# A change to a kernel

A Trainium2 kernel in raw Bass. Each change is traced through the code before it is run; then its result is given, and at the end why.

## The inputs

From the reference program:

~~~python
kernel_name = 'mk_flamingo_gated_d4_seqx_r4_7f4ec8'
~~~

The reference program's inputs, by name, type and shape:

~~~text
x: float32 [4, 512, 256]
ctx_1024: float32 [4, 1601, 256]
mask_Bx1x1xS2_if1: int32 [4, 1, 1, 1601]
g_xattn: float32 [4]
g_ffn: float32 [4]
L0_xattn_Wq: float32 [256, 256]
L0_xattn_bq: float32 [256]
L0_xattn_Wk: float32 [256, 256]
L0_xattn_bk: float32 [256]
L0_xattn_Wv: float32 [256, 256]
L0_xattn_bv: float32 [256]
L0_xattn_Wo: float32 [256, 256]
L0_xattn_bo: float32 [256]
L0_ffn_weight: float32 [256, 256]
L1_xattn_Wq: float32 [256, 256]
L1_xattn_bq: float32 [256]
L1_xattn_Wk: float32 [256, 256]
L1_xattn_bk: float32 [256]
L1_xattn_Wv: float32 [256, 256]
L1_xattn_bv: float32 [256]
L1_xattn_Wo: float32 [256, 256]
L1_xattn_bo: float32 [256]
L1_ffn_gate_w: float32 [8, 256]
L1_ffn_w1: float32 [8, 256, 1024]
L1_ffn_b1: float32 [8, 1024]
L1_ffn_w2: float32 [8, 1024, 256]
L1_ffn_b2: float32 [8, 256]
L2_xattn_Wq: float32 [256, 256]
L2_xattn_bq: float32 [256]
L2_xattn_Wk: float32 [256, 256]
L2_xattn_bk: float32 [256]
L2_xattn_Wv: float32 [256, 256]
L2_xattn_bv: float32 [256]
L2_xattn_Wo: float32 [256, 256]
L2_xattn_bo: float32 [256]
L2_ffn_wg: float32 [256, 8]
L2_ffn_w1: float32 [8, 256, 1024]
L2_ffn_b1: float32 [8, 1024]
L2_ffn_w2: float32 [8, 1024, 256]
L2_ffn_b2: float32 [8, 256]
L3_xattn_Wq: float32 [256, 256]
L3_xattn_bq: float32 [256]
L3_xattn_Wk: float32 [256, 256]
L3_xattn_bk: float32 [256]
L3_xattn_Wv: float32 [256, 256]
L3_xattn_bv: float32 [256]
L3_xattn_Wo: float32 [256, 256]
L3_xattn_bo: float32 [256]
L3_ffn_gate_wi: float32 [256, 1024]
L3_ffn_gate_bi: float32 [1024]
L3_ffn_gate_wo: float32 [1024, 256]
L3_ffn_gate_bo: float32 [256]
L3_ffn_exp_wi: float32 [8, 256, 1024]
L3_ffn_exp_bi: float32 [8, 1024]
L3_ffn_exp_wo: float32 [8, 1024, 256]
L3_ffn_exp_bo: float32 [8, 256]
~~~

## The kernel

This version passes the check below. Parts that the changes do not touch are left out, as marked.

~~~python
from contextlib import ExitStack
from dataclasses import dataclass
import numpy as np
import concourse.bass as bass
import concourse.mybir as mybir
F32, BF16, I32 = mybir.dt.float32, mybir.dt.bfloat16, mybir.dt.int32
U32 = mybir.dt.uint32
ALU, ACT, AX = mybir.AluOpType, mybir.ActivationFunctionType, mybir.AxisListType
B, T, D, S2 = 4, 512, 256, 1601
N = B * T
H, HD = 16, 16
NE, FF = 8, 1024
P = 128
TT = T // P
NT = N // P
DC = D // P
FC = FF // P
KT = -(-S2 // P)
# ... lines 19 to 22 left out
CHUNKS = [(c, min(512, S2 - c)) for c in range(0, S2, 512)]
DMA = 16
class Signal:
    def __init__(self, kn, name, step):
        self.sem = kn.ctx.enter_context(kn.nc.semaphore(name))
        self.step, self.base = step, 0
    def at(self, n):
        return self.base + n * self.step
    def close(self, n):
        self.base += n * self.step
class Kernel:
    def __init__(self, nc, ctx):
        self.nc, self.ctx = nc, ctx
        self.n_names, self.semas = 0, {}
        self.own = {}
    def sbuf(self, ctx, name, shape, dt=F32):
        self.n_names += 1
        return ctx.enter_context(self.nc.sbuf_tensor(f"{name}_{self.n_names}", shape, dt))
    def psum(self, ctx, name, shape, dt=F32):
        self.n_names += 1
        return ctx.enter_context(self.nc.psum_tensor(f"{name}_{self.n_names}", shape, dt))
    def sema(self, name, step=1):
        if name not in self.semas:
            self.semas[name] = Signal(self, name, step)
        return self.semas[name]
    def settle(self, eng, name, instruction):
        own = self.sema(name)
        instruction.then_inc(own.sem, 1)
        own.close(1)
        eng.wait_ge(own.sem, own.base)
        return own.base
    def fence(self, *ends):
        nc = self.nc
        for sem, value in ends:
# ... lines 57 to 78 left out
    dve, (_, n_pow, n_x, n_turned, n_kept) = kn.nc.vector, norm_signals(kn, of)
# ... lines 80 to 87 left out
    pe, (_, _, n_x, n_turned, n_kept) = kn.nc.tensor, norm_signals(kn, of)
# ... lines 89 to 98 left out
    act, (_, _, _, n_turned, n_kept) = kn.nc.scalar, norm_signals(kn, of)
# ... lines 100 to 104 left out
def norm_close(kn, of):
    for s, n in zip(norm_signals(kn, of), (1, 1, NT, NT, NT)):
# ... lines 107 to 113 stand in the diff
        self.vb = sb("p_vb", [P, 2, 4, D])
        if in_parts:
            self.ks = sb("p_ks", [P, self.RING, 3, 512], BF16)
        if rope is not None:
# ... lines 118 to 135 stand in the diff
                    s += 1
                c["end"] = s
                self.chunks.append(c)
                part.append(c)
            self.parts.append(part)
        self.n, self.n_keys = s, k
        self.keys = [x for c in self.chunks for x in c["keys"]]
        self.loaded = 0
    def ended(self, part):
        return self.parts[part][-1]["end"]
    def keys_of(self, part):
        return [x for c in self.parts[part] for x in c["keys"]]
def prepare_weights_sp(kn, p):
    sp, p_w = kn.nc.sync, kn.sema("p_w", DMA)
    sp.dma_start(p.wk[:], p.w["wk"].rearrange("(c p) n -> p c n", p=P)).then_inc(p_w.sem, DMA)
    sp.dma_start(p.bk[:], p.w["bk"]).then_inc(p_w.sem, DMA)
    sp.dma_start(p.wv[:], p.w["wv"].rearrange("(c p) n -> p c n", p=P)).then_inc(p_w.sem, DMA)
# ... lines 153 to 157 left out
    sp, p_full = kn.nc.sync, kn.sema("p_full")
    for c in p.chunks[p.loaded:upto]:
        f, (c0, n) = c["i"] % 4, CHUNKS[c["n_c"]]
        arrived = kn.sema(f"p_ctx{f}", DMA)
# ... lines 162 to 166 left out
def prepare_sp(kn, p, part):
    sp = kn.nc.sync
    def store(x):
        split, kept = kn.sema("p_split_" + x["by"]), kn.sema(f"p_k{x['k'] % p.RING}", DMA)
        sp.wait_ge(split.sem, split.at(x["n"] + 1))
        c0, n = x["c0"], x["cols"]
        sp.dma_start(kn.dram["kready"][x["b"], :, P * x["j"]:P * x["j"] + P, c0:c0 + n].rearrange("a p k -> p a k"),
                     p.ks[:, x["k"] % p.RING, :, 0:n]).then_inc(kept.sem, DMA)
# ... lines 175 to 181 stand in the diff
                    store(held.pop(0))
    for x in held:
# ... lines 184 to 186 left out
    many = len(p.slots)
    pe.wait_ge(p_w.sem, p_w.at(3))
    for c in p.parts[part]:
        f, (c0, n) = c["i"] % 4, CHUNKS[c["n_c"]]
        arrived = kn.sema(f"p_ctx{f}", DMA)
# ... lines 192 to 208 left out
def prepare_act(kn, p, part):
    act, p_full, p_free, p_w = kn.nc.scalar, kn.sema("p_full"), kn.sema("p_free"), kn.sema("p_w", DMA)
    values = kn.dram["values"]
    many = len(p.slots)
    act.wait_ge(p_w.sem, p_w.at(3))
    for c in p.parts[part]:
        c0, n = CHUNKS[c["n_c"]]
        for x in c["keys"]:
# ... lines 217 to 219 left out
            act.wait_ge(p_full.sem, p_full.at(s + 1))
# ... lines 221 to 235 stand in the diff
        kept = kn.sema(f"p_v{f}", DMA)
        if c["i"] >= 2:
            act.wait_ge(kept.sem, kept.at(c["i"] // 2))
        for i, (t, s) in enumerate(c["values"]):
            act.wait_ge(p_full.sem, p_full.at(s + 1))
            act.copy(p.vb[0:KW[t], f, i, :], p.slots[s % many][0:KW[t], 0:D]).then_inc(p_free.sem, 1)
# ... lines 242 to 244 left out
def prepare_split(kn, p, pieces, eng, name):
    if not pieces:
        return
    own = name + "_own"
    p_free, done = kn.sema("p_free"), kn.sema("p_split_" + name)
    for x in pieces:
        if x["by"] != name:
            continue
        f, c0, n = x["k"] % p.RING, x["c0"], x["cols"]
        src = o = p.kf[:, f, 0:n]
        eng.wait_ge(p_free.sem, p_free.at(x["s"] + 1))
        if p.rope is not None:
# ... lines 257 to 263 stand in the diff
        split3(kn, eng, own, kn.cst["ones"][:, 0:1].to_broadcast([P, n]), o, src, [p.ks[:, f, k, 0:n] for k in range(3)],
               p.rope is None).then_inc(done.sem, 1)
def prepare_close(kn, p):
    n = len(p.chunks)
    for name, k in (("p_full", p.n), ("p_free", p.n), ("p_split_pool", p.splits["pool"]), ("p_split_dve", p.splits["dve"])):
        if p.in_parts or "split" not in name:
            kn.sema(name).close(k)
    kn.sema("p_w", DMA).close(3)
    if p.rope is not None:
        kn.sema("p_rope", DMA).close(1)
    for f in range(4):
        kn.sema(f"p_ctx{f}", DMA).close(n // 4)
    names = []
    for k in range(p.RING):
        many = len(range(k, p.n_keys, p.RING))
# ... lines 279 to 285 stand in the diff
    return [(kn.sema(n).sem, kn.sema(n).base) for n in names]
RUNS = ((0, 0, 3), (3, 1, 2), (5, 2, 1))
R_MASK = 16 * 6
R_MAX = R_MASK + 1
R_ALL = R_MAX + 3
HG = 4
NG = H // HG
QC = T // P
VW = HD + 1
VG = HG * VW + 32 - VW
# ... lines 296 to 301 stand in the diff
    b: int = 0
# ... lines 303 to 308 left out
    what: str = ""
# ... lines 310 to 315 stand in the diff
        self.set_of = {}
        self.units, self.count = [], {}
        self.lead = 8 if mask else 12
        self.lay_out()
    def next(self, name, by=1):
        n = self.count.get(name, 0)
        self.count[name] = n + by
        return n
    def add(self, kind, **f):
        u = Unit(kind, **f)
# ... lines 326 to 333 stand in the diff
            u.s = self.next("s")
        elif kind in ("max", "turn", "sum", "norm", "out", "bias"):
            u.m = self.next("m")
        if kind in ("pv", "turn", "sum", "norm", "take", "peak"):
            u.n = self.next(kind)
        self.units.append(u)
        return u
# ... lines 341 to 349 left out
    def project(self, b, engines, what):
        self.add("begin", b=b, what=what)
        for n_c in range(len(CHUNKS) if what != "q" else 0):
            for c in range(DC if "k" in what else 0):
                self.split("k", b, c, n_c, engines)
                yield
            c0, n = CHUNKS[n_c]
            for k in range(c0 // P, -(-(c0 + n) // P)) if "v" in what and not self.ready else ():
                self.add("v", b=b, k=k, j=n_c, last=k == -(-(c0 + n) // P) - 1)
                yield
            self.add("chunk", b=b, k=n_c, what=what)
        for c in range(DC if "q" in what else 0):
            self.split("q", b, c, 0, engines)
# ... lines 363 to 369 stand in the diff
    def chain(self, *gens):
        for g in gens:
            yield from g
    def normalise(self, g, b):
        self.add("sum", b=b, g=g)
        yield
        self.add("norm", b=b, g=g)
        yield
# ... lines 378 to 381 left out
    def attend(self, g, b, *work):
        given = [0] * len(work)
        for k in range(KT):
            for j in range(HG):
                self.add("s2", b=b, g=g, k=k, j=j)
                n = HG * k + j
                for a, (gen, steps, first, last) in enumerate(work):
                    while n >= first and given[a] * (last - first + 1) < steps * (n - first + 1):
                        given[a] += 1
                        next(gen, None)
            if self.late:
                self.add("pv", **self.late.pop())
            self.late.append(dict(b=b, g=g, k=k))
# ... lines 395 to 397 left out
    def lay_out(self):
        lead, self.late = self.lead, []
# ... lines 400 to 413 stand in the diff
        for n, _ in enumerate(self.maxima(0, 0)):
            if n % 2:
                next(v, None)
        for _ in v:
# ... lines 418 to 435 left out
        peaks = (self.chain(self.maxima(2, B - 1, lead), self.maxima(3, B - 1)), MAX_STEPS, 0, JOBS - 1)
# ... lines 437 to 442 left out
    def lay_out_ready(self):
# ... lines 444 to 453 left out
        for _ in self.maxima(0, 0):
# ... lines 455 to 458 left out
        peaks = (self.chain(self.maxima(1, 0), self.maxima(2, 0, 0, lead)), MAX_STEPS + lead, 0, JOBS - 1)
        last = ()
# ... lines 461 to 478 stand in the diff
        for u in reversed(self.units):
            if u.kind == kind and all(v == {"b": u.b, "g": u.g, "k": u.k, "j": u.j}[n] for n, v in f.items()):
                return u
        return None
def head_attention(kn, w, gate, scale, rope, mask, ready, setup):
    nc = kn.nc
    plan = Plan(rope is not None, mask is not None, ready)
    ctx = ExitStack()
    with ctx:
        sb = lambda name, shape, dt=F32: kn.sbuf(ctx, name, shape, dt)
        a = HeadBuffers()
        a.w, a.gate, a.scale, a.rope, a.mask, a.plan, a.ready = w, gate, scale, rope, mask, plan, ready
        a.setup = setup
        a.wq = sb("wq", [P, DC, D])
        if not ready:
            a.wk, a.wv = (sb(n, [P, DC, D]) for n in ("wk", "wv"))
            ctxb = sb("ctxb", [P, 2, DC, 512])
# ... lines 496 to 502 stand in the diff
        kf = sb("kf", [P, 2, 512])
        kr = sb("kr", [P, 2, 512])
        ks = sb("ks", [P, 2, 3, 512], BF16)
        a.kaug = sb("kaug", [P, NG, HG, S2], BF16)
        a.qaug = sb("qaug", [P, NG, HG, T], BF16)
        a.v = sb("v", [P, KT, NG, VG])
        a.vn = sb("vn", [P, KT, NG, HG, HD])
        a.e_t = sb("e_t", [P, 2, HG, T])
# ... lines 511 to 523 left out
            a.fill = sb("fill", [R_ALL - R_MASK, S2], BF16)
        else:
            a.ctx_at = [ctxb[:, 0, :, :], ctxb[:, 1, :, :], a.e_t[:, 1, 0:2, :], a.e_t[:, 1, 2:4, :]]
# ... lines 527 to 536 stand in the diff
        a.xn = a.ot[:].rearrange("p g (a d) -> p (g a) d", d=D)[:, 0:4, :]
# ... lines 538 to 542 left out
        sig = kn.sema
# ... lines 544 to 558 left out
    def __init__(self):
        self.dmas = {}
def head_dma_counts(a, name):
    a.dmas[name] = a.dmas.get(name, 0) + 1
    return a.dmas[name]
def head_sp(kn, a):
    nc, sp, w, plan = kn.nc, kn.nc.sync, a.w, a.plan
# ... lines 566 to 574 stand in the diff
    a.ctx_of, a.arrived, a.stored_of = {}, {}, {}
# ... lines 576 to 581 left out
        if u.kind in ("k", "v"):
            n_c = u.k if u.kind == "k" else u.j
            kv_units[u.b, n_c] = u
    def context(b, n_c, f):
        c0, n = CHUNKS[n_c]
        if ctx_until[f] is not None:
            sp.wait_ge(s_full.sem, s_full.at(ctx_until[f] + 1))
        sp.dma_start(a.ctx_at[f][:, :, 0:n],
                     w["ctxT"][b, :, c0:c0 + n].rearrange("(c p) n -> p c n", p=P)).then_inc(cd[f].sem, DMA)
        a.ctx_of[b, n_c] = (f, n_of(f"ctx{f}"))
        ctx_until[f] = kv_units[b, n_c].s
# ... lines 593 to 616 stand in the diff
                for n_c in range(2):
                    context(u.b, n_c, (n_c + 1) % 2)
            for by, n in set(a.arrived.values()):
                sp.wait_ge(sig(by, DMA).sem, sig(by, DMA).at(n))
# ... lines 621 to 623 left out
        elif u.kind in ("q", "k"):
            c0, n = CHUNKS[u.k] if u.kind == "k" else (0, T)
            dst = w["kparts"] if u.kind == "k" else w["qparts"]
            sp.wait_ge(split[u.by].sem, split[u.by].at(u.n + 1))
# ... lines 628 to 640 stand in the diff
                read = plan.find("s2", b=u.b - 1, g=u.g, k=KT - 1, j=HG - 1).s
# ... lines 642 to 663 left out
def head_ready_sp(kn, a, n_of):
    sp, w, plan, sig = kn.nc.sync, a.w, a.plan, kn.sema
    rope = a.rope is not None
    s_full, m_free, td, ld, rows, filled = sig("s_full"), sig("m_free"), sig("td", DMA), sig("ld", DMA), sig("rows", DMA), sig("filled")
# ... lines 668 to 677 stand in the diff
                     values[b, 0:KW[-1], KT - 1, :]).then_inc(vl.sem, DMA)
        n_of("vl")
        n_of("vl")
    for u in plan.units:
        if u.kind == "begin" and u.b == 0:
            for t, src in ((a.wq, row(w["wq"])), (a.bq, w["bq"])) + (((a.wqr, row(w["wqr"])), (a.bqr, w["bqr"])) if rope else ()):
# ... lines 684 to 690 stand in the diff
                sp.dma_start(t[r:r + h, :, :, :].rearrange("p g j n -> p (g j) n"),
                             a.fill[0:h, 0:n].rearrange("p (a n) -> p a n", a=1).to_broadcast([h, H, n])).then_inc(rows.sem, DMA)
                n_of("rows")
        elif u.kind == "loads":
# ... lines 695 to 713 stand in the diff
# ... lines 714 to 751 left out
def head_split(kn, a, u, eng, name):
    own = name + "_own"
    s_free, done = kn.sema("s_free"), kn.sema("split_" + name)
    stored = kn.sema(f"stored{u.f}", DMA)
    n = CHUNKS[u.k][1] if u.kind == "k" else T
# ... lines 757 to 768 stand in the diff
    before = a.stored_of[u.kind, u.b, u.k, u.j][1] - 1
    if before:
        eng.wait_ge(stored.sem, stored.at(before))
    split3(kn, eng, own, kn.cst["ones"][:, 0:1].to_broadcast([P, n]), o, src, [ks[:, k, 0:n] for k in range(3)],
           a.rope is None and not live).then_inc(done.sem, 1)
def head_pool(kn, a):
    pool, plan = kn.nc.gpsimd, a.plan
    filled, r_full, m_full, m_free = (kn.sema(n) for n in ("filled", "r_full", "m_full", "m_free"))
# ... lines 777 to 784 left out
    pool.memset(a.nm[:], 0.0).then_inc(filled.sem, 1)
    if not a.ready:
# ... lines 787 to 793 stand in the diff
# ... lines 794 to 803 left out
def head_dve(kn, a):
    dve, plan = kn.nc.vector, a.plan
    m_full, m_free, r_full, nm_full = (kn.sema(n) for n in ("m_full", "m_free", "r_full", "nm_full"))
    ld, td, filled, b_scaled = kn.sema("ld", DMA), kn.sema("td", DMA), kn.sema("filled"), kn.sema("b_scaled")
    bv_made, x_done = kn.sema("bv_made"), kn.sema("x_done")
    x, cst = kn.x, kn.cst
    units = lambda kind: [u for u in plan.units if u.kind == kind]
    turns, outs = units("turn"), units("out")
    ld_q = kn.sema("ld_q", DMA)
    if not a.ready:
        setup_dve(kn)
    else:
        dve.wait_ge(ld_q.sem, ld_q.at(a.dmas["ld_q"]))
# ... lines 817 to 819 left out
# ... lines 820 to 826 stand in the diff
                i = norm_tile_dve(kn, a.stats, n)
            norm_stats_dve(kn, "n", a.stats, i)
            dve.wait_ge(ld_q.sem, ld_q.at(a.dmas["ld_q"]))
            dve.tensor_scalar(a.bq[:], a.bq[:], a.scale, None, ALU.mult).then_inc(b_scaled.sem, 1)
# ... lines 831 to 833 left out
        elif u.kind == "bias":
            dve.wait_ge(ld.sem, ld.at(a.dmas["ld"]))
            for g in range(NG):
                i = dve.tensor_scalar(a.bvr[:, g, :], cst["ones"][:], a.bva[:, g:g + 1], None, ALU.mult)
            i.then_inc(bv_made.sem, 1)
# ... lines 839 to 844 stand in the diff
# ... lines 845 to 883 left out
def head_pe(kn, a):
    pe, plan, cst = kn.nc.tensor, a.plan, kn.cst
    s_full, s_free, m_full, m_free = (kn.sema(n) for n in ("s_full", "s_free", "m_full", "m_free"))
    pv_done, z_full, r_full, v_taken, nm_full = (kn.sema(n) for n in ("pv_done", "z_full", "r_full", "v_taken", "nm_full"))
    ld_k, ld, rows, td = (kn.sema(n, DMA) for n in ("ld_k", "ld", "rows", "td"))
    b_scaled, bv_made = kn.sema("b_scaled"), kn.sema("bv_made")
    rope = a.rope is not None
# ... lines 891 to 900 left out
        ident = kn.sema("ident", DMA)
        pe.wait_ge(ident.sem, ident.at(1))
        pe.wait_ge(ld_k.sem, ld_k.at(a.dmas["ld_k"]))
    for u in plan.units:
        if u.kind == "mask":
            mask_pe(kn, a)
        elif u.kind == "ln":
            ld_q = kn.sema("ld_q", DMA)
            if not a.ready:
                pe.wait_ge(s_free.sem, s_free.at(u.s))
# ... lines 911 to 917 stand in the diff
# ... lines 918 to 934 left out
            pe.wait_ge(ld.sem, ld.at(a.dmas["ld"]))
# ... lines 936 to 944 left out
                    pe.wait_ge(rows.sem, rows.at(a.dmas["rows"]))
# ... lines 946 to 961 left out
# ... lines 962 to 967 stand in the diff
# ... lines 968 to 1009 left out
def head_act(kn, a):
    act, plan = kn.nc.scalar, a.plan
    s_full, s_free, m_free, pv_done = (kn.sema(n) for n in ("s_full", "s_free", "m_free", "pv_done"))
    z_full, v_taken, b_scaled, filled = (kn.sema(n) for n in ("z_full", "v_taken", "b_scaled", "filled"))
    ld_k = kn.sema("ld_k", DMA)
# ... lines 1015 to 1031 stand in the diff
            bias = (a.bk,) if u.kind == "k" else ((a.bq, a.bqr) if rope else (a.bq,))
# ... lines 1033 to 1085 left out
        sb = lambda name, shape, dt=F32: kn.sbuf(ctx, name, shape, dt)
        a = WideBuffers()
        a.w, a.gate, a.scale = w, gate, 1.0 / D ** 0.5
        a.wq, a.wo = (sb(n, [P, DC, D]) for n in ("wq", "wo"))
        a.bq = sb("bq", [P, DC])
        a.bvb, a.bob = sb("bvb", [P, D]), sb("bob", [P, D])
# ... lines 1092 to 1094 left out
        a.e_t = sb("e_t", [P, 2, S2])
# ... lines 1096 to 1113 left out
    plan, t, y = [], 0, 0
# ... lines 1115 to 1137 left out
    a.plan, a.n_t = plan, t
    a.at = {p[:4]: p[4] for p in plan}
def wide_sp(kn, a):
    sp, w = kn.nc.sync, a.w
    ld = kn.sema("ld", DMA)
# ... lines 1143 to 1145 left out
        sp.dma_start(a.bq[:], w["bq"]).then_inc(ld.sem, DMA)
# ... lines 1147 to 1154 left out
        keys, values = kn.dram["keys"][b], kn.dram["values"][b]
# ... lines 1156 to 1160 left out
    ld, b_scaled, sc_full, peak, exped = (kn.sema("ld", DMA), kn.sema("b_scaled"), kn.sema("sc_full"),
                                          kn.sema("peak"), kn.sema("exped"))
# ... lines 1163 to 1166 left out
    for kind, b, qc, k0, n in a.plan:
        u, nth = qc % 2, b * QC + qc
# ... lines 1169 to 1191 left out
    pe, cst = kn.nc.tensor, kn.cst
    ld, b_scaled, sc_full, peak, exped = (kn.sema("ld", DMA), kn.sema("b_scaled"), kn.sema("sc_full"),
                                          kn.sema("peak"), kn.sema("exped"))
# ... lines 1195 to 1200 left out
    for kind, b, k, n_c, n in a.plan:
        nth = b * QC + k
# ... lines 1203 to 1255 left out
    for kind, b, k, n_c, n in a.plan:
        nth = b * QC + k
# ... lines 1258 to 1286 left out
QG = 4
QN = NT // QG
class QuantBuffers:
    pass
def quantised_linear(kn, weight, hadamard, gate, ahead, rope):
    ctx = ExitStack()
    with ctx:
        sb = lambda name, shape, dt=F32: kn.sbuf(ctx, name, shape, dt)
# ... lines 1295 to 1302 left out
        a.sc = sb("sc", [P, 2, 4, QG])
# ... lines 1304 to 1312 stand in the diff
        a.slots = [s[:] for s in a.t_slot + a.y_slot]
# ... lines 1314 to 1322 left out
        kn.sema("ld", DMA).close(2)
# ... lines 1324 to 1327 left out
def quant_sp(kn, a):
    sp, ld, zeroed = kn.nc.sync, kn.sema("ld", DMA), kn.sema("zeroed", DMA)
# ... lines 1330 to 1334 left out
    for part in range(len(a.p.parts)):
        prepare_sp(kn, a.p, part)
        for n in range(min(XTILES, 6 * part), min(XTILES, 6 * part + 6)):
# ... lines 1338 to 1347 stand in the diff
        pool.wait_ge(levels.sem, levels.at(i + 1))
        if i >= 2:
# ... lines 1350 to 1364 stand in the diff
    ld, wq_made, h_free, levels = kn.sema("ld", DMA), kn.sema("wq_made"), kn.sema("h_free"), kn.sema("levels")
# ... lines 1366 to 1402 left out
    split = lambda part: prepare_split(kn, a.p, a.p.keys_of(part), dve, "dve")
# ... lines 1404 to 1422 left out
    pe, cst = kn.nc.tensor, kn.cst
    ld, wq_made, xc_made, xq_made = kn.sema("ld", DMA), kn.sema("wq_made"), kn.sema("xc_made"), kn.sema("xq_made")
# ... lines 1425 to 1516 left out
def experts(kn, w, gate, kind, ahead):
    ctx = ExitStack()
    with ctx:
        sb = lambda name, shape, dt=F32: kn.sbuf(ctx, name, shape, dt)
        a = ExpertBuffers()
        a.w, a.gate, a.kind, a.gated = w, gate, kind, kind == "selu"
# ... lines 1523 to 1547 left out
        a.h_slot = [kn.psum(ctx, f"h{i}", [P, FC * P]) for i in range(2)]
        a.y_slot = [kn.psum(ctx, f"y{i}", [P, 512]) for i in range(2)]
# ... lines 1550 to 1556 stand in the diff
            a.next_stats = sb("next_stats", [P, NT, 6])
        a.xn_part = a.hT[:, 0, :, :].rearrange("p f n -> p (f n)").rearrange("p (g d) -> p g d", d=D)
        a.dmas = {}
# ... lines 1560 to 1577 left out
    a.dmas[name] = a.dmas.get(name, 0) + 1
# ... lines 1579 to 1582 left out
    sp, w = kn.nc.sync, a.w
# ... lines 1584 to 1611 left out
    def load(m):
        if m >= 2:
            sp.wait_ge(t_full.sem, t_full.at(m - 1))
        sp.dma_start(a.xt[:, m % 2, :], kn.dram["xs"][P * m:P * m + P, :]).then_inc(xl[m % 2].sem, DMA)
        expert_dma(a, f"xl{m % 2}")
    def store(m):
        sp.wait_ge(y_free.sem, y_free.at(a.first + m + 1))
        sp.dma_start(kn.dram["ys"][P * m:P * m + P, :], a.y[:, m % 2, :]).then_inc(yl[m % 2].sem, DMA)
        expert_dma(a, f"yl{m % 2}")
# ... lines 1621 to 1669 left out
    dve, cst, x, own = kn.nc.vector, kn.cst, kn.x, "dve_own"
    kind, K, KN = a.kind, a.K, a.K * NT
# ... lines 1672 to 1894 left out
def experts_act(kn, a):
# ... lines 1896 to 1938 left out
    if a.p:
# ... lines 1940 to 1958 stand in the diff
    dve.memset(cst["ones"][:], 1.0)
    dve.memset(cst["mhalf"][:], -0.5).then_inc(ready.sem, 1)
    dve.wait_ge(ident.sem, ident.at(1))
# ... lines 1962 to 1968 stand in the diff
    kn.settle(dve, own, dve.tensor_copy(off[:], a.mi[:]))
# ... lines 1970 to 1973 left out
    dve.tensor_copy(a.row, off[:]).then_inc(row_made.sem, 1)
# ... lines 1975 to 1981 stand in the diff
    sp.dma_start(kn.dram["maskrow"], a.row).then_inc(maskrow.sem, DMA)
def mask_pe(kn, a):
    pe, dg_made, live_full = kn.nc.tensor, kn.sema("dg_made"), kn.sema("live_full")
    pe.wait_ge(dg_made.sem, dg_made.at(1))
    pe.matmul(a.pv[:, 0:B], kn.cst["ones"][0:B, :], a.dg[:], start=True, stop=True).then_inc(live_full.sem, 1)
def setup_act(kn):
    act, gates, tanh = kn.nc.scalar, kn.sema("gates", DMA), kn.sema("tanh")
    act.wait_ge(gates.sem, gates.at(2))
    act.activation(kn.gates[:], kn.gates[:], ACT.Tanh).then_inc(tanh.sem, 1)
# ... lines 1991 to 1995 left out
def build(nc, a):
    with ExitStack() as ctx:
# ... lines 1998 to 2009 left out
        for layer in range(4):
# ... lines 2011 to 2014 left out
            ahead = dict(ctxT=a["ctxT"], **{n: a[f"L{layer + 1}_{n}"] for n in ("wk", "bk", "wv")}) if layer < 3 else None
            if layer == 0:
# ... lines 2017 to 2023 stand in the diff
            if layer == 0:
# ... lines 2025 to 2095 left out
~~~

## The check

Each version is built for the chip and then run in the instruction-level simulator with its race detector on. The run must end, and the outputs must be finite and agree with the reference within bounds. A version can fail by a data race, a semaphore race, a deadlock, NaN or inf, wrong values, a read of memory that it has not written, or a refusal by the build. The simulator fills memory that was never written with NaN and refuses most reads of bytes that still belong to an earlier tile.

## Change 1, to the kernel above

~~~diff
--- before.py
+++ after.py
@@ -107,7 +107,7 @@
         s.close(n)
 class Prepared:
     RING = 4
-    def __init__(self, kn, sb, w, slots, in_parts, rope, plan):
+    def __init__(self, kn, sb, w, slots, order, in_parts, rope, plan):
         self.w, self.slots, self.in_parts, self.rope = w, slots, in_parts, rope
         self.wk, self.wv, self.bk = sb("p_wk", [P, DC, D]), sb("p_wv", [P, DC, D]), sb("p_bk", [P, DC])
         self.at, self.kf = sb("p_ctx", [P, 4, DC, 512]), sb("p_kf", [P, self.RING, 512])
@@ -118,18 +118,23 @@
             self.kr = sb("p_kr", [P, self.RING, 512])
             self.turn = sb("p_turn", [P, 2, S2])
         self.chunks, self.splits, s, k = [], dict(pool=0, dve=0), 0, 0
+        self.swaps = [0] * self.RING
         self.parts = []
         for count, engines in plan:
             part = []
             for _ in range(count):
                 i = len(self.chunks)
-                b, n_c = divmod(i, len(CHUNKS))
+                nth, n_c = divmod(i, len(CHUNKS))
+                b = order[nth]
                 c0, n = CHUNKS[n_c]
                 c = dict(b=b, n_c=n_c, i=i, keys=[], values=[])
                 for j in range(DC):
-                    by = engines[k % len(engines)]
-                    c["keys"].append(dict(j=j, s=s, k=k, by=by, n=self.splits[by], b=b, c0=c0, cols=n))
-                    self.splits[by] += 1
+                    by = engines[k % len(engines)] if b in in_parts else ""
+                    c["keys"].append(dict(j=j, s=s, k=k, by=by, n=self.splits.get(by, 0), b=b, c0=c0, cols=n))
+                    if by:
+                        self.splits[by] += 1
+                        self.swaps[k % self.RING] += 1
+                    c["keys"][-1]["swap"] = self.swaps[k % self.RING]
                     s, k = s + 1, k + 1
                 for t in range(c0 // P, -(-(c0 + n) // P)):
                     c["values"].append((t, s))
@@ -175,7 +180,7 @@
     held = []
     for c in p.parts[part]:
         prepare_load_sp(kn, p, min(c["i"] + 4, len(p.chunks)))
-        if p.in_parts:
+        if c["b"] in p.in_parts:
             for x in c["keys"]:
                 held.append(x)
                 if len(held) > 2:
@@ -221,15 +226,15 @@
             if k >= p.RING:
                 act.wait_ge(kept.sem, kept.at(k // p.RING))
             i = act.activation(p.kf[:, f, 0:n], slot[:, 0:n], ACT.Identity, bias=p.bk[:, j:j + 1])
-            if p.in_parts and p.rope is None:
+            if x["by"] and p.rope is None:
                 i = act.activation(p.ks[:, f, 0, 0:n], slot[:, 0:n], ACT.Identity, bias=p.bk[:, j:j + 1])
             i.then_inc(p_free.sem, 1)
-            if p.rope is not None:
+            if x["by"] and p.rope is not None:
                 swapped = kn.sema(f"p_sw{f}", DMA)
                 act.wait_ge(p_free.sem, p_free.at(s + 1))
                 for r in (0, P // 2):
                     act.dma_start(p.kr[r:r + P // 2, f, 0:n], p.kf[P // 2 - r:P - r, f, 0:n]).then_inc(swapped.sem, DMA)
-            if not p.in_parts:
+            if not x["by"]:
                 act.wait_ge(p_free.sem, p_free.at(s + 1))
                 act.dma_start(kn.dram["keys"][c["b"], P * j:P * j + P, c0:c0 + n], p.kf[:, f, 0:n]).then_inc(kept.sem, DMA)
         f = c["i"] % 2
@@ -257,7 +262,7 @@
             swapped, p_rope = kn.sema(f"p_sw{f}", DMA), kn.sema("p_rope", DMA)
             o = p.kr[:, f, 0:n]
             eng.wait_ge(p_rope.sem, p_rope.at(1))
-            eng.wait_ge(swapped.sem, swapped.at(2 * (x["k"] // p.RING + 1)))
+            eng.wait_ge(swapped.sem, swapped.at(2 * x["swap"]))
             eng.tensor_tensor(src, src, p.turn[:, 0, c0:c0 + n], ALU.mult)
             kn.settle(eng, own, eng.tensor_tensor(o, o, p.turn[:, 1, c0:c0 + n], ALU.mult))
             kn.settle(eng, own, eng.tensor_tensor(src, src, o, ALU.add))
@@ -279,7 +284,7 @@
         kn.sema(f"p_k{k}", DMA).close(many)
         names.append(f"p_k{k}")
         if p.rope is not None:
-            kn.sema(f"p_sw{k}", DMA).close(2 * many)
+            kn.sema(f"p_sw{k}", DMA).close(2 * p.swaps[k])
     for k in range(2):
         kn.sema(f"p_v{k}", DMA).close(n // 2)
         names.append(f"p_v{k}")
@@ -296,6 +301,7 @@
 PIECE = 400
 JOBS = HG * KT
 MAX_STEPS = 2 * HG * QC + 2
+READY = (0, 1)
 @dataclass
 class Unit:
     kind: str
@@ -310,6 +316,7 @@
     by: str = ""
     f: int = 0
     last: bool = False
+    at: int = -1
 class Plan:
     def __init__(self, rope, mask, ready):
         self.rope, self.mask, self.ready = rope, mask, ready
@@ -326,8 +333,11 @@
         if kind == "ln":
             u.s = self.count.get("s", 0)
         if kind in ("q", "k"):
-            u.s = self.next("s", 2 if self.rope else 1)
+            if kind == "q" or not self.ready:
+                u.s = self.next("s", 2 if self.rope else 1)
             u.n = self.next("split_" + u.by)
+            if kind == "k" and self.ready:
+                u.at = self.next(f"kl{u.f}")
             u.before = self.set_of.get(u.f)
             self.set_of[u.f] = u
         elif kind in ("v", "s2"):
@@ -363,7 +373,7 @@
             yield
     def split(self, kind, b, c, n_c, engines):
         n = self.next("split")
-        self.add(kind, b=b, j=c, k=n_c, by=engines[n % len(engines)], f=n % (3 if n < 10 and not self.ready else 2))
+        self.add(kind, b=b, j=c, k=n_c, by=engines[n % len(engines)], f=n % (4 if n < 10 and not self.ready else 2))
     def then(self, kind, **f):
         self.add(kind, **f)
         yield
@@ -400,14 +410,16 @@
         if self.ready:
             self.lay_out_ready()
             return
-        for _ in self.project(0, ("pool", "dve"), "k"):
-            pass
+        self.add("mask")
+        for n, _ in enumerate(self.project(0, ("pool", "dve", "pool", "dve", "pool", "pool", "pool", "pool"), "k")):
+            if n == 3:
+                self.add("stats")
         self.add("ln")
         self.add("fetch", b=0, g=0, what="k", k=1, by="kd0")
         for _ in self.project(0, ("dve",), "q"):
             pass
         self.add("fetch", b=0, g=0, what="q", k=NG, by="qd")
-        self.add("mask")
+        self.add("loads")
         for g in range(1, NG):
             self.add("fetch", b=0, g=g, what="k", k=1, by=f"kd{g}")
         v = self.project(0, (), "v")
@@ -461,18 +473,25 @@
         for b in range(B):
             on = b + 1 < B
             queries = [(self.project(b + 1, ("pool",), "q"), 3, 8, 24)] if on else []
-            self.attend(0, b, peaks, *last, *queries)
+            keys = [self.loaded(b + 2)] if self.rope and b + 2 < B and b + 2 not in READY else []
+            given = (len(CHUNKS) * DC // 4, 14, 48)
+            self.attend(0, b, peaks, *last, *queries, *((k, *given) for k in keys))
             after = self.chain(self.maxima(2, b, lead), self.maxima(3, b),
                                *((self.maxima(0, b + 1), self.maxima(1, b + 1), self.maxima(2, b + 1, 0, lead)) if on else ()))
             peaks = (after, MAX_STEPS, 0, JOBS - 1)
             for g in range(1, NG):
                 renew = [self.renew(g - 1, b + 1)] if on else []
-                self.attend(g, b, peaks, *renew, (self.normalise(g - 1, b), 2, 2 * HG, JOBS - 1))
+                self.attend(g, b, peaks, *renew, *((k, *given) for k in keys), (self.normalise(g - 1, b), 2, 2 * HG, JOBS - 1))
             last = (self.renew(NG - 1, b + 1), (self.chain(self.normalise(NG - 1, b), self.output(b)), 2 + TT + 1, 2 * HG, JOBS - 1))
         self.finish()
         for gen in (self.normalise(NG - 1, B - 1), self.output(B - 1)):
             for _ in gen:
                 pass
+    def loaded(self, b):
+        for n_c in range(len(CHUNKS)):
+            for c in range(DC):
+                self.split("k", b, c, n_c, ("pool",))
+                yield
     def renew(self, g, b):
         return self.chain(*(self.then(k, b=b, g=g, what="kq", k=1, by=f"kd{g}") for k in ("fetch", "take"))), 2, 6, 28
     def find(self, kind, **f):
@@ -496,7 +515,7 @@
         a.bq, a.bk = sb("bq", [P, DC]), sb("bk", [P, DC])
         if rope is not None:
             a.wqr, a.bqr = sb("wqr", [P, DC, D]), sb("bqr", [P, DC])
-            a.turn = sb("turn", [P, 2, T])
+            a.turn, a.turn_k = sb("turn", [P, 2, T]), sb("turn_k", [P, 2, S2])
         a.woa = sb("woa", [P, NG, D])
         a.bva = sb("bva", [P, NG])
         a.bob = sb("bob", [P, D])
@@ -527,10 +546,11 @@
             a.fill = a.vn[:].rearrange("p k g j d -> p (k g j d)").bitcast(BF16)
             a.mi, a.off, a.any = sb("mi", [B, S2], I32), sb("off", [B, S2]), sb("any", [B, 1])
             a.row, a.dg = a.mi[:].bitcast(BF16)[:, 0:S2], sb("dg", [B, B])
-            third = a.fill[:, 2 * S2:2 * S2 + 3 * 512].rearrange("p (a n) -> p a n", a=3)
+            more = a.fill[:, 2 * S2:2 * S2 + 6 * 512].rearrange("p (f a n) -> p f a n", f=2, a=3)
         a.split_at = [(kf[:, f, :], kr[:, f, :], ks[:, f, :, :]) for f in range(2)]
         if not ready:
-            a.split_at.append((a.e_t[:, 0, 0, :], a.e_t[:, 0, 1, :], third[:, :, :]))
+            for f in range(2):
+                a.split_at.append((a.e_t[:, 0, 2 * f, :], a.e_t[:, 0, 2 * f + 1, :], more[:, f, :, :]))
         a.v_ones = a.v[:, :, :, 0:HG * VW].rearrange("p k g (j c) -> p k g j c", c=VW)
         a.slots = [s[:] for s in a.s_slot]
         a.stats = a.z[:, 0:6 * NT].rearrange("p (n k) -> p n k", k=6)
@@ -566,9 +586,9 @@
     sig = kn.sema
     rope = a.rope is not None
     s_full, m_free, td = sig("s_full"), sig("m_free"), sig("td", DMA)
-    ld_k, ld_q, ld, rows, filled = sig("ld_k", DMA), sig("ld_q", DMA), sig("ld", DMA), sig("rows", DMA), sig("filled")
+    ld_k, ld = sig("ld_k", DMA), sig("ld", DMA)
     cd = [sig(f"ctx{f}", DMA) for f in range(4)]
-    stored = [sig(f"stored{f}", DMA) for f in range(3)]
+    stored = [sig(f"stored{f}", DMA) for f in range(4)]
     split = {n: sig("split_" + n) for n in ("pool", "dve")}
     row = lambda t: t.rearrange("(c p) n -> p c n", p=P)
     n_of = lambda name: head_dma_counts(a, name)
@@ -593,24 +613,9 @@
     for t, src in ((a.wk, row(w["wk"])), (a.bk, w["bk"])):
         sp.dma_start(t[:], src).then_inc(ld_k.sem, DMA)
         n_of("ld_k")
-    for n_c in range(2):
+    for n_c in range(4):
         context(0, n_c, n_c)
-    setup_first_sp(kn, a)
-    for n_c in range(2, 4):
-        context(0, n_c, n_c)
-    for t, src in ((a.wq, row(w["wq"])), (a.bq, w["bq"])):
-        sp.dma_start(t[:], src).then_inc(ld_q.sem, DMA)
-        n_of("ld_q")
-    spread = lambda t: t.rearrange("p (a n) -> p a n", a=1).to_broadcast([t.shape[0], H, t.shape[1]])
-    sp.wait_ge(filled.sem, filled.at(1))
-    for t, r, h, src in ((a.kaug, R_MAX, R_ALL - R_MAX, a.fill[0:R_ALL - R_MAX, 0:S2]), (a.qaug, R_MASK, 1, a.fill[0:1, 0:T]),
-                         (a.kaug, R_MASK, 1, a.fill[0:1, S2:2 * S2])):
-        sp.dma_start(t[r:r + h, :, :, :].rearrange("p g j n -> p (g j) n"), spread(src)).then_inc(rows.sem, DMA)
-        n_of("rows")
-    for t, src in ((a.wv, row(w["wv"])), (a.woa, w["woa"]), (a.bva, w["bva"]),
-                   (a.bob, w["bo"].rearrange("(a n) -> a n", a=1).to_broadcast([P, D]))):
-        sp.dma_start(t[:], src).then_inc(ld.sem, DMA)
-        n_of("ld")
+    a.dmas["ld_q"], a.dmas["ld"], a.dmas["rows"] = 2, 4, 3
     for at, u in enumerate(plan.units):
         if u.kind == "begin":
             if u.b:
@@ -628,13 +633,14 @@
             sp.dma_start(dst[:, P * u.j:P * u.j + P, c0:c0 + n].rearrange("a p k -> p a k"),
                          a.split_at[u.f][2][:, :, 0:n]).then_inc(stored[u.f].sem, DMA)
             a.stored_of[u.kind, u.b, u.k, u.j] = (u.f, n_of(f"stored{u.f}"))
-        elif u.kind == "mask":
-            setup_rest_sp(kn, a)
-        elif u.kind == "bias":
+        elif u.kind == "loads":
             mask_sp(kn, a)
+            for t, src in ((a.wv, row(w["wv"])), (a.woa, w["woa"]), (a.bva, w["bva"]),
+                           (a.bob, w["bo"].rearrange("(a n) -> a n", a=1).to_broadcast([P, D]))):
+                sp.dma_start(t[:], src).then_inc(ld.sem, DMA)
         elif u.kind == "fetch":
             by = sig(u.by, DMA)
-            for f in range(3):
+            for f in range(4):
                 if a.dmas.get(f"stored{f}"):
                     sp.wait_ge(stored[f].sem, stored[f].at(a.dmas[f"stored{f}"]))
             if u.b:
@@ -668,10 +674,29 @@
     split = {n: sig("split_" + n) for n in ("pool", "dve")}
     stored = [sig(f"stored{f}", DMA) for f in range(2)]
     v_taken, vl, tables, ld_q = sig("v_taken"), sig("vl", DMA), sig("tables", DMA), sig("ld_q", DMA)
+    tables_k = sig("tables_k", DMA)
     values, keys, queries = kn.dram["values"], kn.dram["kready"], kn.dram["qready"]
     row = lambda t: t.rearrange("(c p) n -> p c n", p=P)
     piece = lambda t: t.rearrange("(c t h i) k -> c t i h k", c=DC, t=2, h=H // DC)
-    n_stored = 0
+    splits = [x for x in plan.units if x.kind in ("q", "k")]
+    held = []
+    def store():
+        if held:
+            x = held.pop()
+            (c0, n), to = (CHUNKS[x.k], keys) if x.kind == "k" else ((0, T), queries)
+            sp.wait_ge(split[x.by].sem, split[x.by].at(x.n + 1))
+            sp.dma_start(to[x.b, :, P * x.j:P * x.j + P, c0:c0 + n].rearrange("a p k -> p a k"),
+                         a.split_at[x.f][2][:, :, 0:n]).then_inc(stored[x.f].sem, DMA)
+            a.stored_of[x.kind, x.b, x.k, x.j] = (x.f, n_of(f"stored{x.f}"))
+    def load(x):
+        arrived, (c0, n) = sig(f"kl{x.f}", DMA), CHUNKS[x.k]
+        kf, kr, _ = a.split_at[x.f]
+        src = kn.dram["keys"][x.b, P * x.j:P * x.j + P, c0:c0 + n]
+        sp.dma_start(kf[:, 0:n], src).then_inc(arrived.sem, DMA)
+        for r in (0, P // 2):
+            sp.dma_start(kr[r:r + P // 2, 0:n], src[P // 2 - r:P - r, :]).then_inc(arrived.sem, DMA)
+        for _ in range(3):
+            n_of(f"kl{x.f}")
     def values_of(b):
         sp.dma_start(a.vn[:, 0:KT - 1, :, :, :].rearrange("p k g j d -> p k (g j d)"), values[b, :, 0:KT - 1, :]).then_inc(vl.sem, DMA)
         sp.dma_start(a.vn[0:KW[-1], KT - 1, :, :, :].rearrange("p g j d -> p (g j d)"),
@@ -684,7 +709,7 @@
                 sp.dma_start(t[:], src).then_inc(ld_q.sem, DMA)
                 n_of("ld_q")
             if rope:
-                sp.dma_start(a.turn[:], a.rope[:, :, 0:T]).then_inc(tables.sem, DMA)
+                sp.dma_start(a.turn[:], a.rope[0][:, :, 0:T]).then_inc(tables.sem, DMA)
                 n_of("tables")
             sp.wait_ge(filled.sem, filled.at(1))
             for t, r, h, n in ((a.kaug, R_MAX, R_ALL - R_MAX, S2), (a.qaug, R_MASK, 1, T)):
@@ -695,19 +720,25 @@
             for t, src in ((a.woa, w["woa"]), (a.bva, w["bva"]), (a.bob, w["bo"].rearrange("(a n) -> a n", a=1).to_broadcast([P, D]))):
                 sp.dma_start(t[:], src).then_inc(ld.sem, DMA)
                 n_of("ld")
+            if rope:
+                sp.dma_start(a.turn_k[:], a.rope[1]).then_inc(tables_k.sem, DMA)
+                n_of("tables_k")
             sp.wait_ge(filled.sem, filled.at(2))
             values_of(0)
-        elif u.kind == "q":
-            sp.wait_ge(split[u.by].sem, split[u.by].at(u.n + 1))
-            sp.dma_start(queries[u.b, :, P * u.j:P * u.j + P, :].rearrange("a p k -> p a k"),
-                         a.split_at[u.f][2][:, :, 0:T]).then_inc(stored[u.f].sem, DMA)
-            a.stored_of["q", u.b, 0, u.j] = (u.f, n_of(f"stored{u.f}"))
-            n_stored += 1
+        elif u.kind in ("q", "k"):
+            store()
+            held.append(u)
+            after = splits[splits.index(u) + 1:][0:1]
+            for x in after:
+                if x.kind == "k":
+                    load(x)
         elif u.kind == "fetch":
             by = sig(u.by, DMA)
             if "q" in u.what:
+                store()
                 for f in range(2):
-                    sp.wait_ge(stored[f].sem, stored[f].at(u.b + 1))
+                    last = max(n for (_, b, *_), (at, n) in a.stored_of.items() if b == u.b and at == f)
+                    sp.wait_ge(stored[f].sem, stored[f].at(last))
             if u.b:
                 read = plan.find("s2", b=u.b - 1, g=u.g, k=KT - 1, j=HG - 1).s
                 sp.wait_ge(s_full.sem, s_full.at(read + 1))
@@ -757,12 +788,19 @@
     kf, kr, ks = a.split_at[u.f]
     src, o = kf[:, 0:n], kr[:, 0:n]
     live = a.mask is not None and u.kind == "q"
-    eng.wait_ge(s_free.sem, s_free.at(u.s + (2 if a.rope is not None else 1)))
+    if a.ready and u.kind == "k":
+        arrived, tables = kn.sema(f"kl{u.f}", DMA), kn.sema("tables_k", DMA)
+        eng.wait_ge(arrived.sem, arrived.at(3 * (u.at + 1)))
+        c0 = CHUNKS[u.k][0]
+        table = a.turn_k[:, :, c0:c0 + n]
+    else:
+        eng.wait_ge(s_free.sem, s_free.at(u.s + (2 if a.rope is not None else 1)))
+        if a.rope is not None:
+            tables, table = kn.sema("tables", DMA), a.turn[:, :, 0:n]
     if a.rope is not None:
-        tables = kn.sema("tables", DMA)
         eng.wait_ge(tables.sem, tables.at(1))
-        eng.tensor_tensor(src, src, a.turn[:, 0, 0:n], ALU.mult)
-        kn.settle(eng, own, eng.tensor_tensor(o, o, a.turn[:, 1, 0:n], ALU.mult))
+        eng.tensor_tensor(src, src, table[:, 0, :], ALU.mult)
+        kn.settle(eng, own, eng.tensor_tensor(o, o, table[:, 1, :], ALU.mult))
         kn.settle(eng, own, eng.tensor_tensor(src, src, o, ALU.add))
     if live:
         kn.settle(eng, own, eng.tensor_tensor(src, src, a.mask[1][:, u.b:u.b + 1].to_broadcast([P, n]), ALU.mult))
@@ -787,7 +825,7 @@
         ready = kn.sema("set")
         pool.wait_ge(ready.sem, ready.at(1))
     for u in plan.units:
-        if u.kind == "ln" and not a.ready:
+        if u.kind == "stats":
             norm_pool(kn, "n")
         elif u.kind in ("q", "k") and u.by == "pool":
             head_split(kn, a, u, pool, "pool")
@@ -820,7 +858,7 @@
     for u in plan.units:
         if u.kind in ("q", "k") and u.by == "dve":
             head_split(kn, a, u, dve, "dve")
-        elif u.kind == "ln" and not a.ready:
+        elif u.kind == "stats":
             loaded = kn.sema("x_loaded", DMA)
             dve.wait_ge(loaded.sem, loaded.at(1))
             for n in range(NT):
@@ -839,6 +877,9 @@
             dve.wait_ge(m_full.sem, m_full.at(u.m + 1))
             dve.tensor_tensor(a.bob[:], a.m_slot[u.m % 2][:, 0:D], a.bob[:], ALU.add).then_inc(m_free.sem, 1)
             dve.wait_ge(m_free.sem, m_free.at(u.m + 1))
+            if not a.ready:
+                tanh = kn.sema("tanh")
+                dve.wait_ge(tanh.sem, tanh.at(1))
             kn.settle(dve, "dve_own", dve.tensor_scalar(a.bob[:], a.bob[:], a.gate, None, ALU.mult))
         elif u.kind == "max":
             j, qc, half = u.k // (2 * QC), u.k // 2 % QC, u.k % 2
@@ -911,7 +952,7 @@
                 norm_pe(kn, "n", a.slots, a.xn)
             pe.wait_ge(ld_q.sem, ld_q.at(a.dmas["ld_q"]))
             pe.wait_ge(b_scaled.sem, b_scaled.at(1))
-        elif u.kind in ("q", "k"):
+        elif u.kind == "q" or u.kind == "k" and not a.ready:
             n = CHUNKS[u.k][1] if u.kind == "k" else T
             if u.kind == "k":
                 f, k = a.ctx_of[u.b, u.k]
@@ -962,6 +1003,9 @@
         elif u.kind == "bias":
             slot = take_m(u.m)
             pe.wait_ge(bv_made.sem, bv_made.at(1))
+            if not a.ready:
+                const = kn.sema("const", DMA)
+                pe.wait_ge(const.sem, const.at(5))
             for g in range(NG):
                 m = pe.matmul(slot[:, 0:D], a.bvr[:, g, :], a.woa[:, g, :], start=g == 0, stop=g == NG - 1)
             m.then_inc(m_full.sem, 1)
@@ -1015,17 +1059,17 @@
     rope = a.rope is not None
     norms = [x for x in plan.units if x.kind == "norm"]
     if not a.ready:
+        first_loads_act(kn, a)
         act.wait_ge(ld_k.sem, ld_k.at(a.dmas["ld_k"]))
         act.wait_ge(filled.sem, filled.at(2))
     for u in plan.units:
-        if u.kind == "mask":
-            setup_act(kn)
-        elif u.kind == "ln":
+        if u.kind == "ln":
             if not a.ready:
+                setup_act(kn)
                 norm_act(kn, "n", a.slots)
             act.wait_ge(filled.sem, filled.at(2))
             act.wait_ge(b_scaled.sem, b_scaled.at(1))
-        elif u.kind in ("q", "k"):
+        elif u.kind == "q" or u.kind == "k" and not a.ready:
             n = CHUNKS[u.k][1] if u.kind == "k" else T
             kf, kr, ks = a.split_at[u.f]
             mul = 1.0 if u.kind == "k" else a.scale
@@ -1304,9 +1348,8 @@
         a.stats = sb("stats", [P, NT, 6])
         a.h_slot = [kn.psum(ctx, "h", [P, QG * D])]
         a.p_slot = [kn.psum(ctx, f"p{i}", [P, 512]) for i in range(2)]
-        both = ("pool", "dve")
-        a.p = Prepared(kn, sb, ahead, [s[:] for s in a.p_slot], True, rope,
-                       ((1, ("pool",)), (1, ("pool",)), *((1, both) for _ in range(7)), (4, both), (3, both)))
+        a.p = Prepared(kn, sb, ahead, [s[:] for s in a.p_slot], (2, 0, 3, 1), READY, rope,
+                       (*((1, ("dve",)) for _ in range(9)), (3, ("dve",)), (4, ("dve",))))
         a.t_slot = [kn.psum(ctx, f"t{i}", [P, 2 * D]) for i in range(2)]
         a.y_slot = [kn.psum(ctx, f"y{i}", [P, 2 * D]) for i in range(2)]
         a.zero = sb("zero", [P, D])
@@ -1338,10 +1381,7 @@
             sp.dma_start(kn.dram["xs"][P * n:P * n + P, :], a.zero[:]).then_inc(zeroed.sem, DMA)
 def quant_pool(kn, a):
     pool, levels, xq_made, t_full = kn.nc.gpsimd, kn.sema("levels"), kn.sema("xq_made"), kn.sema("t_full")
-    split = lambda part: prepare_split(kn, a.p, a.p.keys_of(part), pool, "pool")
     norm_pool(kn, "n")
-    split(0)
-    split(1)
     for i in range(QN):
         u = i % 2
         q, h = a.t1[:, u, :, :], a.xh[:, u, :, :]
@@ -1350,15 +1390,7 @@
             pool.wait_ge(t_full.sem, t_full.at(DC + 2 * (i - 1)))
         kn.settle(pool, "pool_own", pool.tensor_tensor(q, q, h, ALU.subtract))
         pool.tensor_tensor(a.xq[:, u, :, :], q, h, ALU.add).then_inc(xq_made.sem, 1)
-        if i == 0:
-            split(2)
-        elif i < QN - 1:
-            split(2 * i + 1)
-            split(2 * i + 2)
-    for part in (7, 8, 9):
-        split(part)
     norm_pool(kn, "c")
-    split(10)
 def quant_dve(kn, a):
     dve, x, own = kn.nc.vector, kn.x, "dve_own"
     POS, NEG, ROUND = 7.0, 8.0, 1.5 * 2.0 ** 23
@@ -1550,7 +1582,8 @@
         a.slots = [s[:] for s in a.bank + a.y_slot]
         a.p = None
         if ahead:
-            a.p = Prepared(kn, sb, ahead, [s[:, 512 * i:512 * i + 512] for s in a.h_slot for i in range(2)], kind == "relu", None,
+            a.p = Prepared(kn, sb, ahead, [s[:, 512 * i:512 * i + 512] for s in a.h_slot for i in range(2)], range(B),
+                           range(B) if kind == "relu" else (), None,
                            ((2, ("pool",)), (5, ("dve",)), (5, ("dve",)), (4, ("dve",))))
         a.stats = a.y[:, 0, 0:6 * NT].rearrange("p (n k) -> p n k", k=6)
         if ahead:
@@ -1940,19 +1973,26 @@
         prepare_act(kn, a.p, 2)
         norm_act(kn, "c", a.slots)
         prepare_act(kn, a.p, 3)
-def setup_first_sp(kn, a):
-    sp, ident, loaded = kn.nc.sync, kn.sema("ident", DMA), kn.sema("x_loaded", DMA)
-    sp.dma_start(kn.cst["ident"][:], a.setup["ident"]).then_inc(ident.sem, DMA)
-    sp.dma_start(kn.x[:], a.setup["x"].rearrange("b (t p) d -> p (b t) d", p=P)).then_inc(loaded.sem, DMA)
-def setup_rest_sp(kn, a):
-    sp, const, mask, gates = kn.nc.sync, kn.sema("const", DMA), kn.sema("mask", DMA), kn.sema("gates", DMA)
-    sp.dma_start(a.mi[:], a.setup["mask"].rearrange("b x y k -> (b x y) k")).then_inc(mask.sem, DMA)
+def first_loads_act(kn, a):
+    act, w = kn.nc.scalar, a.w
+    ident, loaded, const, mask, gates = (kn.sema(n, DMA) for n in ("ident", "x_loaded", "const", "mask", "gates"))
+    ld_q, rows, filled = kn.sema("ld_q", DMA), kn.sema("rows", DMA), kn.sema("filled")
+    spread = lambda t: t.rearrange("p (a n) -> p a n", a=1).to_broadcast([t.shape[0], H, t.shape[1]])
+    act.dma_start(kn.cst["ident"][:], a.setup["ident"]).then_inc(ident.sem, DMA)
+    act.dma_start(a.mi[:], a.setup["mask"].rearrange("b x y k -> (b x y) k")).then_inc(mask.sem, DMA)
+    act.dma_start(kn.x[:], a.setup["x"].rearrange("b (t p) d -> p (b t) d", p=P)).then_inc(loaded.sem, DMA)
+    act.dma_start(a.wq[:], w["wq"].rearrange("(c p) n -> p c n", p=P)).then_inc(ld_q.sem, DMA)
+    act.dma_start(a.bq[:], w["bq"]).then_inc(ld_q.sem, DMA)
     with kn.nc.allow_non_contiguous_dma("8 numbers"):
         for k, n in enumerate(("g_xattn", "g_ffn")):
-            sp.dma_start(kn.gates[:, 4 * k:4 * k + 4],
-                         a.setup[n].rearrange("(a n) -> a n", a=1).to_broadcast([P, 4])).then_inc(gates.sem, DMA)
+            act.dma_start(kn.gates[:, 4 * k:4 * k + 4],
+                          a.setup[n].rearrange("(a n) -> a n", a=1).to_broadcast([P, 4])).then_inc(gates.sem, DMA)
+    act.wait_ge(filled.sem, filled.at(1))
+    for t, r, h, src in ((a.kaug, R_MAX, R_ALL - R_MAX, a.fill[0:R_ALL - R_MAX, 0:S2]), (a.qaug, R_MASK, 1, a.fill[0:1, 0:T]),
+                         (a.kaug, R_MASK, 1, a.fill[0:1, S2:2 * S2])):
+        act.dma_start(t[r:r + h, :, :, :].rearrange("p g j n -> p (g j) n"), spread(src)).then_inc(rows.sem, DMA)
     for n in ("sel", "tri", "iota_e", "aside", "starts"):
-        sp.dma_start(kn.cst[n][:], a.setup[n]).then_inc(const.sem, DMA)
+        act.dma_start(kn.cst[n][:], a.setup[n]).then_inc(const.sem, DMA)
 def setup_dve(kn):
     dve, cst = kn.nc.vector, kn.cst
     ident, ready = kn.sema("ident", DMA), kn.sema("set")
@@ -1962,7 +2002,7 @@
     dve.tensor_copy(cst["identb"][:], cst["ident"][:])
 def mask_dve(kn, a):
     dve, cst, own = kn.nc.vector, kn.cst, "dve_own"
-    mask, row_made, tanh = kn.sema("mask", DMA), kn.sema("row_made"), kn.sema("tanh")
+    mask, row_made = kn.sema("mask", DMA), kn.sema("row_made")
     dg_made, live_full, live_made = kn.sema("dg_made"), kn.sema("live_full"), kn.sema("live_made")
     dve.wait_ge(mask.sem, mask.at(1))
     off, any_ = a.off, a.any
@@ -1975,7 +2015,6 @@
     dve.tensor_scalar(a.dg[:], cst["ident"][0:B, 0:B], any_[:, 0:1], None, ALU.mult).then_inc(dg_made.sem, 1)
     dve.wait_ge(live_full.sem, live_full.at(1))
     dve.tensor_copy(kn.live[:], a.pv[:, 0:B]).then_inc(live_made.sem, 1)
-    dve.wait_ge(tanh.sem, tanh.at(1))
 def mask_sp(kn, a):
     sp, maskrow, row_made = kn.nc.sync, kn.sema("maskrow", DMA), kn.sema("row_made")
     sp.wait_ge(row_made.sem, row_made.at(1))
@@ -2017,7 +2056,7 @@
                 ahead |= dict(wk=a["L1_wkp"], bk=a["L1_bkp"])
             g_x, g_f = kn.gates[:, layer:layer + 1], kn.gates[:, 4 + layer:5 + layer]
             if layer < 3:
-                head_attention(kn, w, g_x, 1 / 16 if layer == 2 else 1 / 4, a["rope"] if layer == 1 else None,
+                head_attention(kn, w, g_x, 1 / 16 if layer == 2 else 1 / 4, (a["rope"], a["ropep"]) if layer == 1 else None,
                                (kn.dram["maskrow"], kn.live) if layer else None, layer > 0, a)
             else:
                 wide_attention(kn, w, g_x)
~~~

### Trace

**Step 1. Hunks in order.**
- `Prepared`: takes `order` and an `in_parts` collection. Keys outside it get `by=""`. New `swaps` and `x["swap"]`.
- `prepare_sp`, `prepare_act`, `prepare_split`, `prepare_close`: decide per chunk or per key; `p_sw{f}` is counted by swaps.
- `Unit.at`, `READY`, `add`: ready `k` units take no `s`, and take a `kl{f}` index.
- `split`: four sets for the first ten splits when not ready.
- `lay_out`: `mask` first, new `stats` and `loads` units, new engine list.
- `lay_out_ready`, `loaded`: rope layers split batches 2 and 3 inside attention.
- Buffers: `turn_k` is added; `third` becomes `more`; there are two `e_t` sets.
- `head_sp`: four contexts at once, other loads moved to ACT or to `loads`, counts preset.
- `head_ready_sp`: `store`, `load`, `tables_k`, late stores.
- `head_split`: a loaded branch. Pool and DVE: norm at `stats`. DVE and PE `bias`: waits on `tanh` and `const`.
- `head_act`: `first_loads_act`, with `setup_act` at `ln`.
- `quantised_linear`: order (2,0,3,1), DVE only; pool splits removed. `experts`: `range(B)` or `()`.
- Setup functions moved; `rope` becomes a pair.

**Step 2. Prepared counts.** The plan is nine parts of 1, then 3, then 4, giving 16 chunks and 11 parts; before it was 2+7+4+3, also 16 and 11. Chunks 0-3 are batch 2 (k 0-7, `by=""`), 4-7 batch 0 (k 8-15, dve), 8-11 batch 3, 12-15 batch 1 (k 24-31). For k=8, f=0: `swaps[0]` becomes 1, and DVE waits `swapped.at(2)`, matching two half DMAs. k=12 gives 4, k=24 gives 6, k=28 gives 8; the close is `2 * p.swaps[k]` = 8. These agree.

**Step 3. Ring across two storing queues.** Does `p_k{f}` mix increments ambiguously? k=4 is stored by ACT, k=8 by SP after `p_split_dve`. ACT writes `kf` for k=8 only after `kept.at(2)`, so store k=4 has fully landed before k=8 exists. One DMA is in flight per semaphore, as the Trainium skill's page on DMA asks. `kr` and `ks` of that slot are protected by the same wait.

**Step 4. Do the removed pool splits leave a waiter?** All quant pieces have `by` of "dve" or "", so `p_split_pool` closes by 0. The calls in `quant_dve` are not printed; formerly parts 2-10 held dve pieces, and the needed ones now are 4-7 and 10. The old plan already put odd k on DVE in each of those parts, so ACT already depended on DVE there. Part 10 now has four chunks: ACT at k=28 waits for k=24's store. SP holds two, so k=24 is stored when k=26 is handled. No cycle appears.

**Step 5. Layer 0 sets.** Splits 0-7 use f=0,1,2,3,0,1,2,3; queries 8 and 9 use f=0,1; later ones n%2. `more` ends at 3202+3072=6274 of 13·4·4·16·2=6656 bf16 columns. It starts at byte 6404, a multiple of 4. The two `e_t[:, 0, ...]` sets take heads 0-1 and 2-3, while contexts 2 and 3 take `e_t[:, 1, ...]`. Before `e_t` or `vn` is overwritten, `for f in range(4)` in the fetch waits for every store. The exact `vn` writers of layer 0 are left out.

**Step 6. Can early `stats` deadlock?** DVE order is mask, splits 1 and 3, stats, then query splits. If its normalised tiles wait for PE transposes at `ln`, PE must finish k units 4-7 first. Their engines are entries 4-7 of the list, all pool, so DVE owes them nothing more. ACT for split 7 reuses set 3, whose dve split 3 precedes `stats`. Pool's norm needs DVE statistics and the `x_loaded` data. That closes.

**Step 7. First mask.** DVE waits `mask.at(1)`, from ACT's queue, and then `live_full`. PE reaches `mask_pe` after `ident` and `ld_k`, whose loads neither engine blocks. `ones` is written before `dg_made`. The removed `tanh` wait returns at `bias`, before the first printed reader `a.gate`. PE takes `const.at(5)`, matching five DMAs. Counts `ld_q` 2, `ld` 4, `rows` 3 match the issued DMAs. `rows` needs `filled.at(1)`, waited on ACT before issue.

**Step 8. Key steps in the rope layer.** `given` is (2,14,48): steps fire at n=14 (0<2) and n=31 (35<36), two per attend, eight over four attends. Batch 2 is done during b=0 and batch 3 during b=1. `renew(0, 2)` first runs in b=1, after them. Layer 2 has `self.rope` false, so `keys=[]`.

**Step 9. Does `load(x)` overwrite a set still being read?** The sets alternate. Queries of b=1 are splits 2 (f=0) and 3 (f=1), the first key is 4 (f=0). Handling 3 calls `store()`, which waits for split 2, then loads 4 into set 0. So `kf` and `kr` are no longer read. Each load has three DMAs, and the pool waits `3 * (u.at + 1)`: 3, then 6. The next load of a set follows its last split, so the counts never overlap. ACT's next query on the set has `before` pointing to the key unit; its wait is not printed.

**Step 10. Late stores.** Pool on split 4 waits for store 2, issued while SP handles 3. A fetch with "q", including "kq", flushes `held` first. At the batch 1 fetch `stored0` waits for 2 while a later key store may be in flight. Can a partial increment fake it? Split 4 writes `ks` only after `stored.at(2)`, so store 2 landed before store 3 was issued. For batch 2, `max` covers its keys and queries on both sets, so the `kready` reads are ordered. The final held key is flushed by later fetches, so `stored_of` is complete.

**Step 11. Values of the rotation.** DRAM `keys` gets biased unrotated keys. `load` swaps halves with `src[P // 2 - r:P - r, :]`, as in `prepare_act`. The table slice is `c0:c0 + n` of `ropep`, reaching 1601. Queries keep `rope[0]`. `tables_k` is waited before the read. The fence over the names from `prepare_close` includes `p_k{f}`, which covers the DRAM keys.

**Step 12. Space.** `turn_k` adds 12808 bytes to layer 1. Against layer 0, that layer's printed extras are `wqr`/`bqr` 2056, `turn` 4096, `turn_k` 12808, `fill` 3202: 22162. Layer 0's are `wk`/`wv` 4096, `ctxb` 8192, `mi` and `off` 12808, plus `any` and `dg`: about 25116. Layer 1 stays below a layer that already fits, as far as printed.

**Step 13. Weighing.** No printed line gives a fault. The riskiest new access is SP's load into `kf`/`kr` of a set just split; `sp.wait_ge(split[x.by].sem, split[x.by].at(x.n + 1))` in `store()` closes it. Remaining doubt sits in ACT's unprinted set waits and DVE's unprinted split calls. The forecast is a pass.

Verdict before the run: it passes the check (chance of passing: 75 in 100).

### Result

The version passed the check. It also gave the right result on a Trainium2 chip.

## Why change 1 passed

A near version failed with a data race:

~~~text
RaceCondition: Single-core race (core 0)
READ(sel_4) without proper synchronization with prior op WRITE(sel_4) that updates const to 16, but this READ only waited on const >= 0. The prior op is SDMA packets on HWDGE queue of Activation (qActDynamicHW) engines 0,1,2,3,4,5,6,7,8,9,10,11,12,13,14,15 (#10 on engine 0).
Prior Instruction I-7506 : ACT DMACopy out=[dt.float32@sel_4_set:[[128, 128], [1, 128]]] in=[dt.float32@in_sel_set:[[128, 128], [1, 128]]] queue=qActDynamicHW mode=Copy oob_is_err=True cce_op=AluOpType.bypass single_packet=False ant_dge_precooked=True  update:S[const]+=16
[cut]
~~~

From that version to this one:

~~~diff
--- before.py
+++ after.py
@@ -1004,4 +1004,7 @@
             slot = take_m(u.m)
             pe.wait_ge(bv_made.sem, bv_made.at(1))
+            if not a.ready:
+                const = kn.sema("const", DMA)
+                pe.wait_ge(const.sem, const.at(5))
             for g in range(NG):
                 m = pe.matmul(slot[:, 0:D], a.bvr[:, g, :], a.woa[:, g, :], start=g == 0, stop=g == NG - 1)
~~~

The place that could most easily have broken is the load of the constants. `first_loads_act` now issues `sel`, `tri`, `iota_e`, `aside` and `starts` from the ACT queue, each adding to `const`. In the layer without `a.ready`, PE's `bias` unit runs `pe.wait_ge(const.sem, const.at(5))`, which demands 80, the full count of five DMAs. No partial count can meet it, so every constant has landed before PE's later work.

The near version lacks only those three lines. Its message names the write of `sel_4`, I-7506, an ACT DMA with `const` going to 16, and a read that "only waited on const >= 0". The cut message does not name the reading instruction; since adding a PE wait cures it, the reader is likely a PE matmul or work ordered behind PE.

The deciding rule comes from the message and the Trainium skill's DMA page together: a partial count does not show that DMA data has landed, and a read that nothing orders behind the DMA's completion is a race. What ordered these reads in the kernel before the change stands on no printed line.

The other new risk, loading `kf`/`kr` in the rope layer, is held by `store()`, which waits `split[x.by].at(x.n + 1)` before the next `load(x)` of that set.

The trace in hindsight. The forecast was right. The step nearest the deciding place is 7: it pairs `const.at(5)` with five DMAs, which recounts correctly, but it does not ask who reads `sel` or what a missing wait would do. Step 13 instead ranks the SP load into `kf`/`kr` as riskiest.

Step 8 is false in its count: the `while` in `attend` has no cap at `last`, and at n=49 the test 70 < 72 holds, so a third step fires in each full attend. The eight key steps run as three, three and two, and end in the third attend. Its conclusion stands, since batch 2 is still done during b=0 and batch 3 during b=1.

Steps 4 and 6 rested partly on left-out lines (`quant_dve`'s split calls, the norm bodies), as did step 9 for ACT's wait on a set. The pass settles these for the simulator, and the chip's right result agrees. The reader of `sel_4` remains unprinted.

To carry over. When constant loads move to another issuing queue, find the first reader of each constant and check that its engine, or one it is ordered behind, waits for the full DMA count.
